# A change to a kernel

A Trainium2 kernel in raw Bass. Each change is traced through the code before it is run; then its result is given, and at the end why.

## The inputs

The reference program's inputs, by name, type and shape:

~~~text
L0_attn_x: float32 [16, 256, 128]
L0_attn_Wq: float32 [128, 128]
L0_attn_bq: float32 [128]
L0_attn_Wk: float32 [128, 128]
L0_attn_bk: float32 [128]
L0_attn_Wv: float32 [128, 128]
L0_attn_bv: float32 [128]
L0_attn_Wo: float32 [128, 128]
L0_attn_bo: float32 [128]
L0_attn_nrope_freq: float32 [1]
L0_ffn_W: float32 [128, 128]
L0_ffn_Wp: float32 [32, 128]
L0_ffn_bp: float32 [32]
L0_ffn_sim: float32 [32, 4]
L0_ffn_temp: float32 [1]
L0_ffn_Wd0: float32 [1, 128]
L0_ffn_Wu0: float32 [128, 1]
L0_ffn_Wd1: float32 [2, 128]
L0_ffn_Wu1: float32 [128, 2]
L0_ffn_Wd2: float32 [4, 128]
L0_ffn_Wu2: float32 [128, 4]
L0_ffn_Wd3: float32 [8, 128]
L0_ffn_Wu3: float32 [128, 8]
~~~

## The kernel

This version passes the check below. Parts that the changes do not touch are left out, as marked.

~~~python
import math
import numpy as np
import concourse.bass as bass
from concourse import mybir
from concourse.alu_op_type import AluOpType as ALU
from contextlib import ExitStack
F32 = mybir.dt.float32
BF16 = mybir.dt.bfloat16
F32R = mybir.dt.float32r
ACT = mybir.ActivationFunctionType
AX = mybir.AxisListType
B, T, E = 16, 256, 128
P = 128
HEADS, HD = 2, 64
ROT = 16
TILES = T // P
PAIRS = B // 2
PT = 2 * TILES
UNITS = 4
VW = E + 1
VT = HEADS * VW
STEPS = PAIRS + 4
RANKS = [1, 2, 4, 8]
EXPERTS = len(RANKS)
RANK = sum(RANKS)
FIRST = [sum(RANKS[:e]) for e in range(EXPERTS)]
PROJ = 32
RW = PROJ + 2 * RANK
ZW = RW + E
BANK = 512
ROWS = 4 * E + PROJ + 2
AT_BV, AT_BO, AT_BP, AT_TEMP, AT_FREQ = 2 * E, 3 * E, 4 * E, 4 * E + PROJ, 4 * E + PROJ + 1
QK_SCALE = HD ** -0.5
EPS = 1e-5
CLAMP_MAX = float(np.log(1.0 / 0.01))
BASE_SPAN, BASE_LOW = 3400.0, 8300.0
ANGLE_STEP = 2.0 * math.pi / (T - 1)
def layer(nc, x, w_attn, vectors, w_ffn, w_down, sim, out):
    x_d = x.rearrange("b (p j) d -> p b (j d)", j=TILES)
    out_d = out.rearrange("b (p j) d -> p b (j d)", j=TILES)
    ctx = ExitStack()
    with ctx:
        def sb(name, shape, dt=F32):
            return ctx.enter_context(nc.sbuf_tensor(name, shape, dt))
        def bank(name):
            return ctx.enter_context(nc.psum_tensor(name, [P, BANK], F32))
        def sem(name):
            return ctx.enter_context(nc.semaphore(name))
        ident, ident_r = sb("ident", [P, P]), sb("ident_r", [P, P], F32R)
        centre = sb("centre", [P, P])
        ones = sb("ones", [PROJ, PROJ])
        power, root = sb("power", [P, PT]), sb("root", [P, PT])
        eps, one, tiny = sb("eps", [P, PT]), sb("one", [P, PT]), sb("tiny", [P, PT])
        code, share = sb("code", [P, RANK]), sb("share", [P, RANK])
        w_raw, vec = sb("w_raw", [P, 4 * E]), sb("vec", [P, ROWS])
        w_qk, wo_c, turned = sb("w_qk", [P, 2 * E]), sb("wo_c", [P, E]), sb("turned", [P, 2 * P])
        w_up, w_low = sb("w_up", [P, 4 * E], F32R), sb("w_low", [P, 4 * E], F32R)
        bias_y, mean_w = sb("bias_y", [P, E]), sb("mean_w", [P, 4])
        ffn_raw, down_raw = sb("ffn_raw", [P, E + RANK]), sb("down_raw", [PROJ + RANK, E])
        w_mix, w_z = sb("w_mix", [P, ZW]), sb("w_z", [P, ZW])
        wu_raw = sb("wu_raw", [P, PT, 2, 16])
        wu_up, wu_low = sb("wu_up", [P, PT, E], F32R), sb("wu_low", [P, PT, E], F32R)
        sim_raw, sim_sq = sb("sim_raw", [PROJ, EXPERTS]), sb("sim_sq", [PROJ, EXPERTS])
        sim_n, sim_r, heat = sb("sim_n", [PROJ, EXPERTS]), sb("sim_r", [PROJ, RANK]), sb("heat", [PROJ, 2])
        bp_t, bias_b = sb("bp_t", [PROJ, P]), sb("bias_b", [P, RW])
        freq_c, pos, expo, inv_freq = sb("freq_c", [P, 4]), sb("pos", [P, TILES]), sb("expo", [P, ROT]), sb("inv_freq", [P, ROT])
        angle, waves = sb("angle", [P, 4, TILES, ROT]), sb("waves", [P, 2, TILES, ROT])
        cos_x, sin_x = sb("cos_x", [P, TILES, 4, 2, ROT]), sb("sin_x", [P, TILES, 4, 2, ROT])
        x_all, y_all = sb("x_all", [P, B * T]), sb("y_all", [P, PAIRS * PT, VW])
        v_all = sb("v_all", [P, B * TILES * VT])
        stats1, tmp1 = sb("stats1", [P, PT, 6]), sb("tmp1", [P, 3, PT])
        ve1, mean1, rs1, nm1 = sb("ve1", [P, 2, PT]), sb("mean1", [P, 2, PT]), sb("rs1", [P, 2, PT]), sb("nm1", [P, 2, PT])
        xn, xn_up, xn_low = sb("xn", [P, PT, E]), sb("xn_up", [P, PT, P], F32R), sb("xn_low", [P, PT, P], F32R)
        qk, turn, qk_t = sb("qk", [P, PT, 4, HD]), sb("turn", [P, 2, TILES * 4, 2, ROT]), sb("qk_t", [P, 2, 2, T])
        neg_max = sb("neg_max", [P, UNITS, TILES])
        probs, probs_t = sb("probs", [P, UNITS, TILES, T]), sb("probs_t", [P, UNITS, TILES, T])
        den = sb("den", [P, UNITS, TILES])
        sq_y, var_y, rsy = sb("sq_y", [P, PT, VW]), sb("var_y", [P, PT]), sb("rsy", [P, PT])
        stats2, tmp2, ve2 = sb("stats2", [P, PT, 6]), sb("tmp2", [P, 3, PT]), sb("ve2", [P, PT])
        std2, least2, eps2 = sb("std2", [P, PT]), sb("least2", [P, PT]), sb("eps2", [P, PT])
        x2_t, bias_s, route = sb("x2_t", [P, PT, P]), sb("bias_s", [P, PT, RW]), sb("route", [P, PT, RW])
        proj_sq, norm2, inv_norm = sb("proj_sq", [P, PT, PROJ]), sb("norm2", [P, PT]), sb("inv_norm", [P, PT])
        top, below, logit, expl = sb("top", [P, PT]), sb("below", [P, PT, RANK]), sb("logit", [P, PT, RANK]), sb("expl", [P, PT, RANK])
        total, key, key_top = sb("total", [P, PT]), sb("key", [P, PT, RANK]), sb("key_top", [P, PT])
        picked, gate = sb("picked", [P, PT, RANK]), sb("gate", [P, PT, RANK])
        gated, gated_t = sb("gated", [P, PT, 2, 16], F32R), sb("gated_t", [P, P], F32R)
        sq_z, var_z, rsz = sb("sq_z", [P, PT, E]), sb("var_z", [P, PT]), sb("rsz", [P, PT])
        ps_s0 = bank("ps_s0")
        ps_s1 = bank("ps_s1")
        ps_a = bank("ps_a")
        ps_b = bank("ps_b")
        ps_c = bank("ps_c")
        ps_d = bank("ps_d")
        ps_z0, ps_z1 = bank("ps_z0"), bank("ps_z1")
        ps_s = (ps_s0, ps_s1)
        unit_bank = (ps_a, ps_b, ps_c, ps_a)
        qkv_bank = (ps_b, ps_d, ps_c, ps_d)
        qkt_bank = (ps_s1, ps_c)
        ps_z = [z[:, 0:2 * ZW].rearrange("p (t c) -> p t c", t=2) for z in (ps_z0, ps_z1)]
        x_loaded, stored = sem("x_loaded"), sem("stored")
        vec_loaded, attn_loaded, ffn_loaded = sem("vec_loaded"), sem("attn_loaded"), sem("ffn_loaded")
        pool_consts, dve_consts = sem("pool_consts"), sem("dve_consts")
        fold_mm, turned_out, fold_link, w_up_ready, front_ready = (
            sem("fold_mm"), sem("turned_out"), sem("fold_link"), sem("w_up_ready"), sem("front_ready"))
# ... lines 105 to 107 left out
        heat_in, heat_ready, sim_norm = sem("heat_in"), sem("heat_ready"), sem("sim_norm")
        post_mm, post_dve, post_link = sem("post_mm"), sem("post_dve"), sem("post_link")
        link1, var1, pool1, rstd1 = sem("link1"), sem("var1"), sem("pool1"), sem("rstd1")
        xn_ready, xt_done, xt_out, xt_low = sem("xn_ready"), sem("xt_done"), sem("xt_out"), sem("xt_low")
# ... lines 112 to 119 left out
        squared, norm_ready, inv_norm_ready = sem("squared"), sem("norm_ready"), sem("inv_norm_ready")
        route_link, logits_ready, exps_ready, gated_ready = (
            sem("route_link"), sem("logits_ready"), sem("exps_ready"), sem("gated_ready"))
        dt_done, dt_out, z_done, varz, eps_z, rstdz = (
            sem("dt_done"), sem("dt_out"), sem("z_done"), sem("varz"), sem("eps_z"), sem("rstdz"))
        out_ready = sem("out_ready")
        def has(n):
            return 0 <= n < PAIRS
        def rows(n, t):
            return slice(n * PT * E + t * E, n * PT * E + (t + 1) * E)
        PASSES = range(-1, PAIRS + 2)
        block = ctx.enter_context(nc.Block())
# ... lines 132 to 148 left out
        def _(pool):
            pool.memset(ident[:, :], 0.0).then_inc(pool_consts, 1)
            pool.iota(pos[:, :], pattern=[[1, TILES]], base=0, channel_multiplier=TILES,
                      allow_small_or_imprecise_dtypes=True).then_inc(rope_link, 1)
            pool.iota(expo[:, :], pattern=[[1, ROT]], base=0, channel_multiplier=0,
                      allow_small_or_imprecise_dtypes=True).then_inc(rope_link, 1)
            pool.wait_ge(pool_consts, 1)
            pool.affine_select(out=ident[:, :], in_=ident[:, :], compare_op=ALU.not_equal, fill=1.0,
                               base=0, pattern=[[-1, P]], channel_multiplier=1).then_inc(pool_consts, 1)
            pool.memset(one[:, :], 1.0)
            pool.memset(eps[:, :], EPS)
            pool.memset(tiny[:, :], 1e-24)
            pool.memset(root[:, :], 0.5)
            pool.memset(power[:, :], -0.5).then_inc(pool_consts, 1)
            pool.memset(v_all[:, :].rearrange("p (t c) -> p t c", c=VW)[:, :, E:VW], 1.0)
            pool.memset(y_all[:, :, E:VW], (EPS * E) ** 0.5).then_inc(pool_consts, 1)
            pool.memset(wu_raw[:, :, :, :], 0.0)
            pool.memset(gated[:, :, :, :].bitcast(F32), 0.0)
            pool.memset(wu_up[:, :, :].bitcast(F32), 0.0)
            pool.memset(wu_low[:, :, :].bitcast(F32), 0.0).then_inc(pool_consts, 1)
            pool.wait_ge(pool_consts, 5)
            pool.tensor_copy(ident_r[:, :], ident[:, :]).then_inc(pool_consts, 1)
            def norm_rows(n):
                k = n % 2
                pool.wait_ge(var1, n + 1)
                pool.tensor_tensor(rs1[:, k, :], ve1[:, k, :], power[:, :], ALU.pow).then_inc(pool1, 1)
            def norm_shift(n):
                k = n % 2
                pool.wait_ge(pool1, 2 * n + 1)
                pool.tensor_tensor(nm1[:, k, :], mean1[:, k, :], rs1[:, k, :], ALU.mult).then_inc(pool1, 1)
                pool.wait_ge(pool1, 2 * n + 2)
                pool.tensor_tensor(nm1[:, k, :], nm1[:, k, :], one[:, :], ALU.add).then_inc(rstd1, 1)
            def rope(n, b):
                if n == 0 and b == 0:
# ... lines 183 to 195 left out
            def inverse_lengths(n):
                pool.wait_ge(norm_ready, n + 1)
                pool.tensor_tensor(inv_norm[:, :], norm2[:, :], power[:, :], ALU.pow).then_inc(inv_norm_ready, 1)
            def factors_y(n):
                pool.wait_ge(vary, 2 * n + 2)
                pool.tensor_tensor(rsy[:, :], var_y[:, :], power[:, :], ALU.pow).then_inc(rstdy, 1)
            def factors_z(n):
                pool.wait_ge(varz, n + 1)
                pool.tensor_tensor(var_z[:, :], var_z[:, :], eps2[:, :], ALU.add).then_inc(eps_z, 1)
                pool.wait_ge(eps_z, n + 1)
                pool.tensor_tensor(rsz[:, :], var_z[:, :], power[:, :], ALU.pow).then_inc(rstdz, 1)
            def deviation(n):
                pool.wait_ge(var2, n + 1)
                pool.tensor_tensor(std2[:, :], ve2[:, :], root[:, :], ALU.pow).then_inc(std_ready, 1)
            def scaled_guards(n):
                pool.tensor_tensor(eps2[:, :], ve2[:, :], eps[:, :], ALU.mult)
                pool.tensor_tensor(least2[:, :], ve2[:, :], tiny[:, :], ALU.mult).then_inc(least_ready, 1)
            norm_rows(0)
            norm_shift(0)
            pool.wait_ge(rope_link, 6)
            pool.tensor_tensor(inv_freq[:, :], freq_c[:, 3:4].to_broadcast([P, ROT]), expo[:, :], ALU.pow).then_inc(inv_ready, 1)
            for a in PASSES:
                if has(a - 2):
                    inverse_lengths(a - 2)
                if has(a - 1):
# ... lines 221 to 227 left out
                if a == 0:
                    pool.wait_ge(post_link, 2)
                    pool.tensor_tensor(sim_n[:, :], sim_sq[:, :], power[0:PROJ, 0:EXPERTS], ALU.pow).then_inc(sim_norm, 1)
                if has(a - 2):
# ... lines 232 to 239 left out
        def _(act):
            act.dma_start(vec[:, :], vectors.partition_broadcast(P)).then_inc(vec_loaded, 16)
            act.dma_start(ffn_raw[:, :], w_ffn).then_inc(ffn_loaded, 16)
            act.dma_start(down_raw[:, :], w_down).then_inc(ffn_loaded, 16)
            act.dma_start(sim_raw[:, :], sim).then_inc(ffn_loaded, 16)
            act.wait_ge(vec_loaded, 16)
            act.activation(freq_c[:, 1:2], vec[:, AT_FREQ:AT_FREQ + 1], ACT.Exp, scale=-1.0).then_inc(rope_link, 1)
            def turned_weights():
                act.wait_ge(fold_mm, 1)
                act.activation(turned[:, :], ps_z0[:, 0:2 * P], ACT.Copy).then_inc(turned_out, 1)
            def normalise_first():
                act.wait_ge(rstd1, 1)
                for t in range(PT):
                    act.activation(xn[:, t, :], x_all[:, rows(0, t)], ACT.Identity,
                                   bias=nm1[:, 0, t:t + 1], scale=rs1[:, 0, t:t + 1]).then_inc(xn_ready, 1)
            def normalise(n):
                for t in (2, 3):
                    act.activation(xn[:, t, :], x_all[:, rows(n, t)], ACT.Identity,
                                   bias=nm1[:, n % 2, t:t + 1], scale=rs1[:, n % 2, t:t + 1]).then_inc(xn_ready, 1)
            def rows_up(n):
                act.wait_ge(xt_done, n + 1)
                act.activation(xn_up[:, :, :].rearrange("p t c -> p (t c)"), ps_b[:, :], ACT.Copy).then_inc(xt_out, 1)
            def qk_copy(n, t):
                act.wait_ge(qkv_done, n * 4 + t + 1)
                act.activation(qk[:, t, :, :].rearrange("p g c -> p (g c)"), qkv_bank[t][:, 0:2 * E], ACT.Copy).then_inc(qk_out, 1)
            def v_copy(n, t):
                if n == 0 and t == 0:
                    act.wait_ge(pool_consts, 4)
                at = (n * PT + t) * VT
                act.activation(v_all[:, at:at + VT].rearrange("p (h c) -> p h c", h=HEADS)[:, :, 0:E],
                               qkv_bank[t][:, 2 * E:4 * E].rearrange("p (h c) -> p h c", h=HEADS), ACT.Copy).then_inc(v_out, 1)
            def qkt_copy(n, b):
                act.wait_ge(qkt_done, n * 2 + b + 1)
                act.activation(qk_t[:, b, :, :], qkt_bank[b][:, :].rearrange("p (a t) -> p a t", a=2), ACT.Copy).then_inc(qkt_out, 1)
            def exps(n, u):
                act.wait_ge(max_ready, n * 4 + u + 1)
                for j in range(TILES):
                    last = act.activation(probs[:, u, j, :], ps_s[u % 2][:, j * T:(j + 1) * T], ACT.Exp,
                                          bias=neg_max[:, u, j:j + 1])
                last.then_inc(probs_ready, 1)
            def probs_copy(n, u):
                act.wait_ge(pt_done, n * 4 + u + 1)
                act.activation(probs_t[:, u, :, :], unit_bank[u][:, :].rearrange("p (a t) -> p a t", a=TILES), ACT.Copy).then_inc(pt_out, 1)
            def variance_y(n, b):
                act.wait_ge(y_ready, n * 4 + 2 * b + 2)
                for t in (2 * b, 2 * b + 1):
                    last = act.activation(sq_y[:, t, :], y_all[:, n * PT + t, :], ACT.Square, scale=E ** -0.5,
                                          accum_out=var_y[:, t:t + 1])
                last.then_inc(vary, 1)
            def x2_copy(n):
                act.wait_ge(x2t_done, n + 1)
                act.activation(x2_t[:, :, :].rearrange("p t c -> p (t c)"), ps_s0[:, :], ACT.Copy).then_inc(x2t_out, 1)
            def squares(n):
                act.wait_ge(route_ready, 2 * n + 2)
                act.activation(proj_sq[:, :, :], route[:, :, 0:PROJ], ACT.Square).then_inc(squared, 1)
            def expert_exps(n):
                act.wait_ge(logits_ready, n + 1)
                act.activation(expl[:, :, :], logit[:, :, :], ACT.Exp).then_inc(exps_ready, 1)
            def gated_copy(n):
                act.wait_ge(dt_done, n + 1)
                act.activation(gated_t[:, :], ps_d[:, 0:P], ACT.Copy).then_inc(dt_out, 1)
            def variance_z(n):
                for t in range(PT):
                    act.wait_ge(z_done, n * 2 + t // 2 + 1)
                    last = act.activation(sq_z[:, t, :], ps_z[t // 2][:, t % 2, RW:ZW], ACT.Square, scale=E ** -0.5,
                                          accum_out=var_z[:, t:t + 1])
                last.then_inc(varz, 1)
# ... lines 307 to 366 left out
        def _(dve):
# ... lines 368 to 372 left out
            last.then_inc(dve_consts, 1)
            dve.wait_ge(pool_consts, 2)
            dve.tensor_scalar(centre[:, :], ident[:, :], -1.0 / E, None, ALU.add).then_inc(dve_consts, 1)
            links = {}
            def link(ins, chain, least=0):
                links[chain] = max(links.get(chain, 0), least) + 1
                ins.then_inc(chain, 1)
                dve.wait_ge(chain, links[chain])
            def stats(n, t):
                if t == 0:
                    dve.wait_ge(x_loaded, (n + 1) * 16)
                ins = dve.bn_stats(stats1[:, t, :], x_all[:, rows(n, t)])
                if t == PT - 1:
                    ins.then_inc(link1, 1)
            def gap(n):
                dve.wait_ge(link1, n * 3 + 1)
                dve.tensor_tensor(tmp1[:, 0, :], stats1[:, :, 1], stats1[:, :, 4], ALU.subtract).then_inc(link1, 1)
                dve.scalar_tensor_tensor(tmp1[:, 1, :], stats1[:, :, 2], EPS * E, stats1[:, :, 5], ALU.add, ALU.add)
            def mean(n):
                dve.wait_ge(link1, n * 3 + 2)
                dve.scalar_tensor_tensor(mean1[:, n % 2, :], tmp1[:, 0, :], -0.5, stats1[:, :, 4], ALU.mult, ALU.subtract)
                dve.scalar_tensor_tensor(tmp1[:, 2, :], tmp1[:, 0, :], 0.25, tmp1[:, 0, :], ALU.mult, ALU.mult).then_inc(link1, 1)
            def variance(n):
                dve.wait_ge(link1, n * 3 + 3)
                dve.scalar_tensor_tensor(ve1[:, n % 2, :], tmp1[:, 1, :], 1.0 / E, tmp1[:, 2, :], ALU.mult, ALU.add).then_inc(var1, 1)
            def normalise(n, half):
                if half == 0:
                    dve.wait_ge(rstd1, n + 1)
                for t in (2 * half, 2 * half + 1):
                    dve.tensor_scalar(xn[:, t, :], x_all[:, rows(n, t)], rs1[:, n % 2, t:t + 1], nm1[:, n % 2, t:t + 1],
                                      ALU.mult, ALU.add).then_inc(xn_ready, 1)
            def rows_low(n):
                dve.wait_ge(xt_out, n + 1)
                dve.tensor_tensor(xn_low[:, :, :].rearrange("p t c -> p (t c)"), ps_b[:, :],
                                  xn_up[:, :, :].rearrange("p t c -> p (t c)").bitcast(F32), ALU.subtract).then_inc(xt_low, 1)
            def row_max(n, u):
                dve.wait_ge(scores_done, n * 4 + u + 1)
                dve.tensor_reduce(neg_max[:, u, :], ps_s[u % 2][:, :].rearrange("p (j k) -> p j k", j=TILES),
                                  AX.X, ALU.max, negate=True).then_inc(max_ready, 1)
            def weights_sum(n, u):
                dve.wait_ge(pv_done, n * 4 + u + 1)
                dve.reciprocal(den[:, u, :], unit_bank[u][:, 0:TILES * VW].rearrange("p (j c) -> p j c", j=TILES)[:, :, E]).then_inc(den_ready, 1)
            def add_head(n, u, j):
                b, h = u // 2, u % 2
                if n == 0 and u == 0 and j == 0:
                    dve.wait_ge(pool_consts, 4)
                dve.wait_ge(den_ready, n * 4 + u + 1)
                y = y_all[:, n * PT + 2 * b + j, 0:E]
                ins = dve.scalar_tensor_tensor(y, unit_bank[u][:, j * VW:j * VW + E], den[:, u, j:j + 1],
                                               bias_y[:, :] if h == 0 else y, ALU.mult, ALU.add)
                if j == TILES - 1:
                    ins.then_inc(y_ready, 1)
            def residual_y(n, t):
                dve.wait_ge(rstdy, n + 1)
                dve.scalar_tensor_tensor(x_all[:, rows(n, t)], y_all[:, n * PT + t, 0:E], rsy[:, t:t + 1],
                                         x_all[:, rows(n, t)], ALU.mult, ALU.add).then_inc(x2_ready, 1)
            def stats_2(n, t):
                dve.wait_ge(x2_ready, n * 4 + t + 1)
                ins = dve.bn_stats(stats2[:, t, :], x_all[:, rows(n, t)])
                if t == PT - 1:
                    ins.then_inc(link2, 1)
            def gap_2(n):
                dve.wait_ge(link2, n * 3 + 1)
                dve.tensor_tensor(tmp2[:, 0, :], stats2[:, :, 1], stats2[:, :, 4], ALU.subtract).then_inc(link2, 1)
            def square_2(n):
                dve.wait_ge(link2, n * 3 + 2)
                dve.scalar_tensor_tensor(tmp2[:, 1, :], stats2[:, :, 2], EPS * E, stats2[:, :, 5], ALU.add, ALU.add)
                dve.scalar_tensor_tensor(tmp2[:, 2, :], tmp2[:, 0, :], 0.25, tmp2[:, 0, :], ALU.mult, ALU.mult).then_inc(link2, 1)
            def variance_2(n):
                dve.wait_ge(link2, n * 3 + 3)
                dve.scalar_tensor_tensor(ve2[:, :], tmp2[:, 1, :], 1.0 / E, tmp2[:, 2, :], ALU.mult, ALU.add).then_inc(var2, 1)
            def scaled_bias(n):
                dve.wait_ge(std_ready, n + 1)
                dve.tensor_tensor(bias_s[:, :, :], bias_b[:, :].unsqueeze(1).to_broadcast([P, PT, RW]),
                                  std2[:, :].unsqueeze(2).to_broadcast([P, PT, RW]), ALU.mult).then_inc(scaled, 1)
            def add_bias(n, k):
                dve.wait_ge(scaled, n + 1)
                dve.wait_ge(r_done, n * 2 + k + 1)
                dve.tensor_tensor(route[:, 2 * k:2 * k + 2, :], ps_z[k][:, :, 0:RW],
                                  bias_s[:, 2 * k:2 * k + 2, :], ALU.add).then_inc(route_ready, 1)
            def rank_wide(row):
                return row[:, :].unsqueeze(2).to_broadcast([P, PT, RANK])
            def top_logit(n):
                dve.wait_ge(route_ready, n * 2 + 2)
                dve.tensor_reduce(top[:, :], route[:, :, PROJ + RANK:RW], AX.X, ALU.max).then_inc(route_link, 1)
            def square_sum(n):
                dve.wait_ge(squared, n + 1)
                dve.tensor_reduce(norm2[:, :], proj_sq[:, :, :], AX.X, ALU.add).then_inc(route_link, 1)
            def length(n):
                dve.wait_ge(least_ready, n + 1)
                dve.wait_ge(route_link, n * 10 + 2)
                dve.tensor_tensor(norm2[:, :], norm2[:, :], least2[:, :], ALU.max).then_inc(norm_ready, 1)
            def below_top(n):
                dve.wait_ge(route_link, n * 10 + 1)
                dve.tensor_tensor(below[:, :, :], route[:, :, PROJ + RANK:RW], rank_wide(top), ALU.subtract).then_inc(route_link, 1)
            def keys(n):
                dve.wait_ge(route_link, n * 10 + 3)
                dve.scalar_tensor_tensor(key[:, :, :], below[:, :, :], 0.0,
                                         code[:, :].unsqueeze(1).to_broadcast([P, PT, RANK]), ALU.is_ge, ALU.mult).then_inc(route_link, 1)
            def top_key(n):
                dve.wait_ge(route_link, n * 10 + 4)
                dve.tensor_reduce(key_top[:, :], key[:, :, :], AX.X, ALU.max).then_inc(route_link, 1)
            def logits(n):
                dve.wait_ge(inv_norm_ready, n + 1)
                dve.tensor_tensor(logit[:, :, :], below[:, :, :], rank_wide(inv_norm), ALU.mult).then_inc(logits_ready, 1)
            def is_top(n):
                dve.wait_ge(route_link, n * 10 + 5)
                dve.tensor_tensor(key[:, :, :], key[:, :, :], rank_wide(key_top), ALU.is_equal).then_inc(route_link, 1)
            def shares(n):
                dve.wait_ge(exps_ready, n + 1)
                dve.tensor_tensor(expl[:, :, :], expl[:, :, :], share[:, :].unsqueeze(1).to_broadcast([P, PT, RANK]), ALU.mult).then_inc(route_link, 1)
            def pick(n):
                dve.wait_ge(route_link, n * 10 + 6)
                dve.tensor_tensor(picked[:, :, :], key[:, :, :], route[:, :, PROJ:PROJ + RANK], ALU.mult)
            def sum_exps(n):
                dve.wait_ge(route_link, n * 10 + 7)
                dve.tensor_reduce(total[:, :], expl[:, :, :], AX.X, ALU.add).then_inc(route_link, 1)
            def invert_sum(n):
                dve.wait_ge(route_link, n * 10 + 8)
                dve.reciprocal(total[:, :], total[:, :]).then_inc(route_link, 1)
            def gates(n):
                dve.wait_ge(route_link, n * 10 + 9)
                dve.tensor_tensor(gate[:, :, :], picked[:, :, :], rank_wide(total), ALU.mult).then_inc(route_link, 1)
            def gates_up(n):
                dve.wait_ge(route_link, n * 10 + 10)
                dve.tensor_copy(gated[:, :, 0, 0:RANK], gate[:, :, :]).then_inc(gated_ready, 1)
            def gates_low(n):
                dve.wait_ge(gated_ready, n * 2 + 1)
                dve.tensor_tensor(gated[:, :, 1, 0:RANK], gate[:, :, :], gated[:, :, 0, 0:RANK].bitcast(F32),
                                  ALU.subtract).then_inc(gated_ready, 1)
            def residual_z(n, t):
                if t == 0:
                    dve.wait_ge(rstdz, n + 1)
                dve.scalar_tensor_tensor(x_all[:, rows(n, t)], ps_z[t // 2][:, t % 2, RW:ZW], rsz[:, t:t + 1],
                                         x_all[:, rows(n, t)], ALU.mult, ALU.add).then_inc(out_ready, 1)
            def later_weights(part):
                if part == 0:
                    dve.wait_ge(ffn_loaded, 48)
                    dve.wait_ge(pool_consts, 6)
                    link(dve.tensor_tensor(sim_sq[:, :], sim_raw[:, :], sim_raw[:, :], ALU.mult), post_link)
                    dve.tensor_copy(wu_raw[:, :, :, 0:RANK].rearrange("p t h c -> p (t h) c"),
                                    ffn_raw[:, E:E + RANK].unsqueeze(1).to_broadcast([P, 2 * PT, RANK])).then_inc(post_dve, 1)
                elif part == 1:
                    dve.wait_ge(post_mm, 1)
                    link(dve.tensor_scalar(sim_sq[:, :], ps_z1[0:PROJ, P:P + EXPERTS], 1e-24, None, ALU.max), post_link)
                    dve.tensor_copy(bp_t[:, :], ps_z1[0:PROJ, 0:P])
                    dve.tensor_copy(w_mix[:, RW:ZW], ps_z0[:, 0:E])
                    dve.tensor_copy(w_mix[:, 0:PROJ + RANK], ps_z0[:, E:E + PROJ + RANK]).then_inc(post_dve, 1)
                elif part == 2:
                    dve.wait_ge(post_mm, 2)
                    for t in range(PT):
                        rr = slice(32 * t, 32 * t + 32)
                        last = dve.tensor_copy(wu_up[rr, t, :], ps_z0[rr, 0:E])
                    link(last, post_link)
                    for t in range(PT):
                        rr = slice(32 * t, 32 * t + 32)
                        last = dve.tensor_tensor(wu_low[rr, t, :], ps_z0[rr, 0:E], wu_up[rr, t, :].bitcast(F32), ALU.subtract)
                    last.then_inc(post_dve, 1)
                elif part == 3:
                    dve.wait_ge(sim_norm, 1)
                    dve.wait_ge(heat_ready, 1)
                    link(dve.tensor_tensor(sim_n[:, :], sim_raw[:, :], sim_n[:, :], ALU.mult), post_link)
                    for x_, r in enumerate(RANKS):
                        last = dve.tensor_scalar(sim_r[:, FIRST[x_]:FIRST[x_] + r], sim_n[:, x_:x_ + 1].to_broadcast([PROJ, r]),
                                                 heat[:, 0:1], None, ALU.mult)
                    last.then_inc(post_dve, 1)
                elif part == 4:
                    dve.wait_ge(post_mm, 3)
                    dve.tensor_copy(bias_b[:, PROJ + RANK:RW], ps_z1[:, RANK:2 * RANK])
                    dve.tensor_copy(bias_b[:, 0:PROJ], vec[:, AT_BP:AT_BP + PROJ])
                    dve.tensor_copy(w_mix[:, PROJ + RANK:RW], ps_z1[:, 0:RANK]).then_inc(post_dve, 1)
                else:
                    dve.wait_ge(post_mm, 4)
                    dve.tensor_copy(w_z[:, :], ps_z0[:, 0:ZW]).then_inc(post_dve, 1)
            for t in range(PT):
                stats(0, t)
# ... lines 549 to 552 left out
            links[rope_link] = 3
            link(dve.tensor_scalar(freq_c[:, 2:3], freq_c[:, 1:2], 1.0, None, ALU.add), rope_link)
            link(dve.reciprocal(freq_c[:, 2:3], freq_c[:, 2:3]), rope_link)
            dve.tensor_scalar(expo[:, :], expo[:, :], -1.0 / ROT, None, ALU.mult)
            link(dve.tensor_scalar(freq_c[:, 3:4], freq_c[:, 2:3], BASE_SPAN, BASE_LOW, ALU.mult, ALU.add), rope_link)
            dve.wait_ge(attn_loaded, 16)
            link(dve.tensor_reduce(mean_w[:, 0:1], w_raw[:, 3 * E:4 * E], AX.X, ALU.add), fold_link)
            link(dve.tensor_scalar(mean_w[:, 0:1], mean_w[:, 0:1], 1.0 / E, None, ALU.mult), fold_link)
            link(dve.tensor_scalar(wo_c[:, :], w_raw[:, 3 * E:4 * E], mean_w[:, 0:1], None, ALU.subtract), fold_link)
            dve.wait_ge(fold_mm, 2)
            link(dve.scalar_tensor_tensor(w_qk[:, :], vec[:, 0:2 * E], 1.0 / E, ps_a[:, 0:2 * E], ALU.mult, ALU.add), fold_link)
            dve.tensor_scalar(w_up[:, 0:E], w_qk[:, 0:E], QK_SCALE, None, ALU.mult)
            dve.tensor_copy(w_up[:, E:2 * E], w_qk[:, E:2 * E]).then_inc(w_up_ready, 1)
            dve.wait_ge(w_up_ready, 1)
            dve.scalar_tensor_tensor(w_low[:, 0:E], w_qk[:, 0:E], QK_SCALE, w_up[:, 0:E].bitcast(F32), ALU.mult, ALU.subtract)
            dve.tensor_tensor(w_low[:, E:2 * E], w_qk[:, E:2 * E], w_up[:, E:2 * E].bitcast(F32), ALU.subtract)
            dve.wait_ge(fold_mm, 3)
            folded = ((slice(2 * E, 3 * E), ps_z1[:, 0:E]), (slice(3 * E, 4 * E), ps_z0[:, 0:E]))
            for cols, src in folded:
                last = dve.tensor_copy(w_up[:, cols], src)
            last.then_inc(w_up_ready, 1)
            dve.wait_ge(w_up_ready, 2)
            for cols, src in folded:
                last = dve.tensor_tensor(w_low[:, cols], src, w_up[:, cols].bitcast(F32), ALU.subtract)
            last.then_inc(front_ready, 1)
            rows_low(0)
# ... lines 579 to 604 left out
            for a in PASSES:
# ... lines 606 to 608 left out
                if nxt and a >= 0:
                    rows_low(a + 1)
                if done:
                    top_logit(a - 2)
                    square_sum(a - 2)
                if now:
                    row_max(a, 0)
                if done:
                    length(a - 2)
                if last_:
                    weights_sum(a - 1, 3)
                if done:
                    below_top(a - 2)
                if last_:
# ... lines 623 to 628 left out
                if a == 1:
                    later_weights(5)
                if done:
                    keys(a - 2)
                if has(a + 3):
                    stats(a + 3, 0)
                if done:
                    top_key(a - 2)
                    logits(a - 2)
                    is_top(a - 2)
                if has(a + 3):
                    stats(a + 3, 1)
                    stats(a + 3, 2)
                if done:
                    shares(a - 2)
                    pick(a - 2)
                if has(a + 3):
                    stats(a + 3, 3)
                if done:
                    sum_exps(a - 2)
                if last_:
                    residual_y(a - 1, 0)
                if done:
                    invert_sum(a - 2)
                if has(a + 3):
                    gap(a + 3)
                if done:
                    gates(a - 2)
                if has(a + 3):
                    mean(a + 3)
                if done:
                    gates_up(a - 2)
                if has(a + 3):
                    variance(a + 3)
                if done:
                    gates_low(a - 2)
                if now:
                    row_max(a, 2)
                if last_:
                    residual_y(a - 1, 1)
                    residual_y(a - 1, 2)
                if now:
                    row_max(a, 3)
                    weights_sum(a, 0)
                if a == 0:
                    later_weights(2)
                if last_:
                    stats_2(a - 1, 0)
# ... lines 677 to 698 left out
                if far:
                    normalise(a + 2, 0)
                if done:
                    residual_z(a - 2, 0)
                    residual_z(a - 2, 1)
                    residual_z(a - 2, 2)
                if done:
                    residual_z(a - 2, 3)
                if now:
# ... lines 708 to 723 left out
        def _(pe):
            def turn_x(n):
                pe.wait_ge(xn_ready, 4 * n + 4)
                if n >= 2:
                    pe.wait_ge(y_ready, 4 * (n - 2) + 2)
                elif n == 1:
                    pe.wait_ge(v_out, 1)
                for t in range(PT):
                    last = pe.transpose(ps_b[:, t * P:(t + 1) * P], xn[:, t, :], ident[:, :])
                last.then_inc(xt_done, 1)
            def project_qkv(n, t, bank_free):
                pe.wait_ge(xt_low, n + 1)
                pe.wait_ge(*bank_free)
                q = qkv_bank[t]
                pe.matmul(q[:, :], xn_low[:, t, :], w_up[:, :], start=True, stop=False)
                pe.matmul(q[:, :], xn_up[:, t, :], w_low[:, :], start=False, stop=False)
                pe.matmul(q[:, :], xn_up[:, t, :], w_up[:, :], start=False, stop=True).then_inc(qkv_done, 1)
            def turn_qk(n, b, bank_free):
                pe.wait_ge(rope_done, n * 2 + b + 1)
                pe.wait_ge(*bank_free)
                for a_ in range(2):
                    for j in range(TILES):
                        last = pe.transpose(qkt_bank[b][:, a_ * T + j * P:a_ * T + (j + 1) * P],
                                            qk[:, 2 * b + j, 2 * a_:2 * a_ + 2, :].rearrange("p g c -> p (g c)"), ident[:, :])
                last.then_inc(qkt_done, 1)
            def scores(n, b, bank_free):
                pe.wait_ge(qkt_out, n * 2 + b + 1)
                pe.wait_ge(*bank_free)
                for j in range(TILES):
                    for h in range(HEADS):
                        r = slice(h * HD, (h + 1) * HD)
                        last = pe.matmul(ps_s[h][:, j * T:(j + 1) * T], qk_t[r, b, 0, j * P:(j + 1) * P],
                                         qk_t[r, b, 1, :], start=True, stop=True)
                        if j == TILES - 1:
                            last.then_inc(scores_done, 1)
            def turn_probs(n, u, bank_free):
                pe.wait_ge(probs_ready, n * 4 + u + 1)
                pe.wait_ge(*bank_free)
                for i in range(TILES):
                    for j in range(TILES):
                        last = pe.transpose(unit_bank[u][:, i * T + j * P:i * T + (j + 1) * P],
                                            probs[:, u, j, i * P:(i + 1) * P], ident[:, :])
                last.then_inc(pt_done, 1)
            def weigh(n, u):
                b, h = u // 2, u % 2
                pe.wait_ge(pt_out, n * 4 + u + 1)
                for j in range(TILES):
                    for i in range(TILES):
                        at = (n * PT + 2 * b + i) * VT + h * VW
                        last = pe.matmul(unit_bank[u][:, j * VW:(j + 1) * VW], probs_t[:, u, i, j * P:(j + 1) * P],
                                         v_all[:, at:at + VW], start=(i == 0), stop=(i == TILES - 1))
                last.then_inc(pv_done, 1)
            def turn_x2(n):
                pe.wait_ge(x2_ready, 4 * n + 4)
                if has(n + 1):
                    pe.wait_ge(probs_ready, 4 * (n + 1) + 3)
                else:
                    pe.wait_ge(x2t_out, n)
                for t in range(PT):
                    last = pe.transpose(ps_s0[:, t * P:(t + 1) * P], x_all[:, rows(n, t)], ident[:, :])
                last.then_inc(x2t_done, 1)
            def project_z(n, k):
                if n == 0:
                    pe.wait_ge(post_dve, 6)
                else:
                    pe.wait_ge(out_ready, 4 * (n - 1) + 2 * k + 2)
                pe.wait_ge(x2t_out, n + 1)
                for t in range(2):
                    last = pe.matmul(ps_z[k][:, t, :], x2_t[:, 2 * k + t, :], w_z[:, :], start=(t == 0), stop=False,
                                     skip_group_check=True)
                last.then_inc(r_done, 1)
            def turn_gated(n, bank_free):
                pe.wait_ge(gated_ready, 2 * n + 2)
                pe.wait_ge(*bank_free)
                pe.transpose(ps_d[:, 0:P].bitcast(F32R), gated[:, :, :, :].rearrange("p t h c -> p (t h c)"),
                             ident_r[:, :]).then_inc(dt_done, 1)
            def low_rank(n):
                pe.wait_ge(dt_out, n + 1)
                for k in range(2):
                    for wu in (wu_up, wu_low):
                        last = pe.matmul(ps_z[k][:, :, RW:ZW], gated_t[:, :], wu[:, 2 * k:2 * k + 2, :],
                                         start=False, stop=True, skip_group_check=True)
                    last.then_inc(z_done, 1)
            def later_weights(part):
                if part == 0:
                    pe.wait_ge(post_link, 1)
                    pe.wait_ge(front_ready, 1)
                    pe.matmul(ps_z1[0:PROJ, P:P + EXPERTS], ones[:, :], sim_sq[:, :], start=True, stop=True)
                    pe.transpose(ps_z1[0:PROJ, 0:P], vec[:, AT_BP:AT_BP + PROJ], ident[:, :])
                    pe.matmul(ps_z0[:, 0:E], ffn_raw[:, 0:E], centre[:, :], start=True, stop=True)
                    pe.transpose(ps_z0[:, E:E + PROJ + RANK], down_raw[:, :],
                                 ident[0:PROJ + RANK, 0:PROJ + RANK]).then_inc(post_mm, 1)
                elif part == 1:
                    pe.wait_ge(post_dve, 2)
                    pe.matmul(ps_z0[:, 0:E], wu_raw[:, :, :, :].rearrange("p t h c -> p (t h c)"), centre[:, :],
                              start=True, stop=True).then_inc(post_mm, 1)
                elif part == 2:
                    pe.wait_ge(post_dve, 4)
                    pe.matmul(ps_z1[:, 0:RANK], down_raw[0:PROJ, :], sim_r[:, :], start=True, stop=True)
                    pe.matmul(ps_z1[:, RANK:2 * RANK], bp_t[:, :], sim_r[:, :], start=True, stop=True).then_inc(post_mm, 1)
                else:
                    pe.wait_ge(post_dve, 5)
                    pe.matmul(ps_z0[:, 0:ZW], centre[:, :], w_mix[:, :], start=True, stop=True).then_inc(post_mm, 1)
            pe.wait_ge(dve_consts, 2)
            pe.wait_ge(attn_loaded, 16)
            pe.matmul(ps_z0[:, 0:P], w_raw[:, 2 * E:3 * E], centre[:, :], start=True, stop=True)
            pe.wait_ge(vec_loaded, 16)
            pe.transpose(ps_z0[:, P:2 * P], vec[:, AT_BV:AT_BV + E], ident[:, :]).then_inc(fold_mm, 1)
            pe.matmul(ps_a[:, 0:2 * E], centre[:, :], w_raw[:, 0:2 * E], start=True, stop=True).then_inc(fold_mm, 1)
            pe.wait_ge(turned_out, 1)
            pe.wait_ge(fold_link, 3)
            pe.matmul(ps_z1[:, 0:E], turned[0:HD, 0:P], wo_c[0:HD, :], start=True, stop=True)
            pe.matmul(ps_z0[:, 0:E], turned[HD:2 * HD, 0:P], wo_c[HD:2 * HD, :], start=True, stop=True)
            pe.matmul(ps_s0[:, 0:E], turned[:, P:2 * P], wo_c[:, :], start=True, stop=True).then_inc(fold_mm, 1)
            turn_x(0)
            pe.wait_ge(front_ready, 1)
            for a in PASSES:
                now, nxt, last_, done = has(a), has(a + 1), has(a - 1), has(a - 2)
                if now:
                    turn_qk(a, 1, (y_ready, 4 * (a - 1) + 3) if last_ else (v_out, 3))
# ... lines 844 to 855 left out
                if a == 0:
                    later_weights(1)
                if done:
                    turn_gated(a - 2, (v_out, 4 * (a + 1) + 2) if nxt else (v_out, 4 * PAIRS) if now else (dt_out, a - 2))
                if now:
                    weigh(a, 0)
                if done:
                    low_rank(a - 2)
                if now:
# ... lines 865 to 891 left out
def kernel(**inputs):
    import concourse.bacc as bacc
    from concourse.bass_utils import run_bass_kernel_spmd
    def attn(n):
        return np.asarray(inputs["L0_attn_" + n])
    def ffn(n):
        return np.asarray(inputs["L0_ffn_" + n])
# ... lines 899 to 907 left out
    args = [nc.dram_tensor(name, a.shape, mybir.dt.from_np(a.dtype), kind="ExternalInput").ap() for name, a in arrays.items()]
    out = nc.dram_tensor("out", (B, T, E), F32, kind="ExternalOutput").ap()
# ... lines 910 to 913 left out
~~~

## The check

Each version is built for the chip and then run in the instruction-level simulator with its race detector on. The run must end, and the outputs must be finite and agree with the reference within bounds. A version can fail by a data race, a semaphore race, a deadlock, NaN or inf, wrong values, a read of memory that it has not written, or a refusal by the build. The simulator fills memory that was never written with NaN and refuses most reads of bytes that still belong to an earlier tile.

## Change 1, to the kernel above

~~~diff
--- before.py
+++ after.py
@@ -25,6 +25,7 @@
 RANK = sum(RANKS)
 FIRST = [sum(RANKS[:e]) for e in range(EXPERTS)]
 PROJ = 32
+LANE = P // PT
 RW = PROJ + 2 * RANK
 ZW = RW + E
 BANK = 512
@@ -46,7 +47,7 @@
             return ctx.enter_context(nc.psum_tensor(name, [P, BANK], F32))
         def sem(name):
             return ctx.enter_context(nc.semaphore(name))
-        ident, ident_r = sb("ident", [P, P]), sb("ident_r", [P, P], F32R)
+        ident = sb("ident", [P, P])
         centre = sb("centre", [P, P])
         ones = sb("ones", [PROJ, PROJ])
         power, root = sb("power", [P, PT]), sb("root", [P, PT])
@@ -58,8 +59,7 @@
         bias_y, mean_w = sb("bias_y", [P, E]), sb("mean_w", [P, 4])
         ffn_raw, down_raw = sb("ffn_raw", [P, E + RANK]), sb("down_raw", [PROJ + RANK, E])
         w_mix, w_z = sb("w_mix", [P, ZW]), sb("w_z", [P, ZW])
-        wu_raw = sb("wu_raw", [P, PT, 2, 16])
-        wu_up, wu_low = sb("wu_up", [P, PT, E], F32R), sb("wu_low", [P, PT, E], F32R)
+        wu_raw, wu_z = sb("wu_raw", [P, PT, LANE]), sb("wu_z", [P, PT, E])
         sim_raw, sim_sq = sb("sim_raw", [PROJ, EXPERTS]), sb("sim_sq", [PROJ, EXPERTS])
         sim_n, sim_r, heat = sb("sim_n", [PROJ, EXPERTS]), sb("sim_r", [PROJ, RANK]), sb("heat", [PROJ, 2])
         bp_t, bias_b = sb("bp_t", [PROJ, P]), sb("bias_b", [P, RW])
@@ -82,8 +82,8 @@
         proj_sq, norm2, inv_norm = sb("proj_sq", [P, PT, PROJ]), sb("norm2", [P, PT]), sb("inv_norm", [P, PT])
         top, below, logit, expl = sb("top", [P, PT]), sb("below", [P, PT, RANK]), sb("logit", [P, PT, RANK]), sb("expl", [P, PT, RANK])
         total, key, key_top = sb("total", [P, PT]), sb("key", [P, PT, RANK]), sb("key_top", [P, PT])
-        picked, gate = sb("picked", [P, PT, RANK]), sb("gate", [P, PT, RANK])
-        gated, gated_t = sb("gated", [P, PT, 2, 16], F32R), sb("gated_t", [P, P], F32R)
+        picked = sb("picked", [P, PT, RANK])
+        gated, gated_t = sb("gated", [P, PT, LANE]), sb("gated_t", [P, P])
         sq_z, var_z, rsz = sb("sq_z", [P, PT, E]), sb("var_z", [P, PT]), sb("rsz", [P, PT])
         ps_s0 = bank("ps_s0")
         ps_s1 = bank("ps_s1")
@@ -162,12 +162,10 @@
             pool.memset(power[:, :], -0.5).then_inc(pool_consts, 1)
             pool.memset(v_all[:, :].rearrange("p (t c) -> p t c", c=VW)[:, :, E:VW], 1.0)
             pool.memset(y_all[:, :, E:VW], (EPS * E) ** 0.5).then_inc(pool_consts, 1)
-            pool.memset(wu_raw[:, :, :, :], 0.0)
-            pool.memset(gated[:, :, :, :].bitcast(F32), 0.0)
-            pool.memset(wu_up[:, :, :].bitcast(F32), 0.0)
-            pool.memset(wu_low[:, :, :].bitcast(F32), 0.0).then_inc(pool_consts, 1)
+            pool.memset(wu_raw[:, :, :], 0.0)
+            pool.memset(gated[:, :, :], 0.0)
+            pool.memset(wu_z[:, :, :], 0.0).then_inc(pool_consts, 1)
             pool.wait_ge(pool_consts, 5)
-            pool.tensor_copy(ident_r[:, :], ident[:, :]).then_inc(pool_consts, 1)
             def norm_rows(n):
                 k = n % 2
                 pool.wait_ge(var1, n + 1)
@@ -460,46 +458,39 @@
                 dve.tensor_reduce(norm2[:, :], proj_sq[:, :, :], AX.X, ALU.add).then_inc(route_link, 1)
             def length(n):
                 dve.wait_ge(least_ready, n + 1)
-                dve.wait_ge(route_link, n * 10 + 2)
+                dve.wait_ge(route_link, n * 9 + 2)
                 dve.tensor_tensor(norm2[:, :], norm2[:, :], least2[:, :], ALU.max).then_inc(norm_ready, 1)
             def below_top(n):
-                dve.wait_ge(route_link, n * 10 + 1)
+                dve.wait_ge(route_link, n * 9 + 1)
                 dve.tensor_tensor(below[:, :, :], route[:, :, PROJ + RANK:RW], rank_wide(top), ALU.subtract).then_inc(route_link, 1)
             def keys(n):
-                dve.wait_ge(route_link, n * 10 + 3)
+                dve.wait_ge(route_link, n * 9 + 3)
                 dve.scalar_tensor_tensor(key[:, :, :], below[:, :, :], 0.0,
                                          code[:, :].unsqueeze(1).to_broadcast([P, PT, RANK]), ALU.is_ge, ALU.mult).then_inc(route_link, 1)
             def top_key(n):
-                dve.wait_ge(route_link, n * 10 + 4)
+                dve.wait_ge(route_link, n * 9 + 4)
                 dve.tensor_reduce(key_top[:, :], key[:, :, :], AX.X, ALU.max).then_inc(route_link, 1)
             def logits(n):
                 dve.wait_ge(inv_norm_ready, n + 1)
                 dve.tensor_tensor(logit[:, :, :], below[:, :, :], rank_wide(inv_norm), ALU.mult).then_inc(logits_ready, 1)
             def is_top(n):
-                dve.wait_ge(route_link, n * 10 + 5)
+                dve.wait_ge(route_link, n * 9 + 5)
                 dve.tensor_tensor(key[:, :, :], key[:, :, :], rank_wide(key_top), ALU.is_equal).then_inc(route_link, 1)
             def shares(n):
                 dve.wait_ge(exps_ready, n + 1)
                 dve.tensor_tensor(expl[:, :, :], expl[:, :, :], share[:, :].unsqueeze(1).to_broadcast([P, PT, RANK]), ALU.mult).then_inc(route_link, 1)
             def pick(n):
-                dve.wait_ge(route_link, n * 10 + 6)
+                dve.wait_ge(route_link, n * 9 + 6)
                 dve.tensor_tensor(picked[:, :, :], key[:, :, :], route[:, :, PROJ:PROJ + RANK], ALU.mult)
             def sum_exps(n):
-                dve.wait_ge(route_link, n * 10 + 7)
+                dve.wait_ge(route_link, n * 9 + 7)
                 dve.tensor_reduce(total[:, :], expl[:, :, :], AX.X, ALU.add).then_inc(route_link, 1)
             def invert_sum(n):
-                dve.wait_ge(route_link, n * 10 + 8)
+                dve.wait_ge(route_link, n * 9 + 8)
                 dve.reciprocal(total[:, :], total[:, :]).then_inc(route_link, 1)
             def gates(n):
-                dve.wait_ge(route_link, n * 10 + 9)
-                dve.tensor_tensor(gate[:, :, :], picked[:, :, :], rank_wide(total), ALU.mult).then_inc(route_link, 1)
-            def gates_up(n):
-                dve.wait_ge(route_link, n * 10 + 10)
-                dve.tensor_copy(gated[:, :, 0, 0:RANK], gate[:, :, :]).then_inc(gated_ready, 1)
-            def gates_low(n):
-                dve.wait_ge(gated_ready, n * 2 + 1)
-                dve.tensor_tensor(gated[:, :, 1, 0:RANK], gate[:, :, :], gated[:, :, 0, 0:RANK].bitcast(F32),
-                                  ALU.subtract).then_inc(gated_ready, 1)
+                dve.wait_ge(route_link, n * 9 + 9)
+                dve.tensor_tensor(gated[:, :, 0:RANK], picked[:, :, :], rank_wide(total), ALU.mult).then_inc(gated_ready, 1)
             def residual_z(n, t):
                 if t == 0:
                     dve.wait_ge(rstdz, n + 1)
@@ -508,10 +499,10 @@
             def later_weights(part):
                 if part == 0:
                     dve.wait_ge(ffn_loaded, 48)
-                    dve.wait_ge(pool_consts, 6)
+                    dve.wait_ge(pool_consts, 5)
                     link(dve.tensor_tensor(sim_sq[:, :], sim_raw[:, :], sim_raw[:, :], ALU.mult), post_link)
-                    dve.tensor_copy(wu_raw[:, :, :, 0:RANK].rearrange("p t h c -> p (t h) c"),
-                                    ffn_raw[:, E:E + RANK].unsqueeze(1).to_broadcast([P, 2 * PT, RANK])).then_inc(post_dve, 1)
+                    dve.tensor_copy(wu_raw[:, :, 0:RANK],
+                                    ffn_raw[:, E:E + RANK].unsqueeze(1).to_broadcast([P, PT, RANK])).then_inc(post_dve, 1)
                 elif part == 1:
                     dve.wait_ge(post_mm, 1)
                     link(dve.tensor_scalar(sim_sq[:, :], ps_z1[0:PROJ, P:P + EXPERTS], 1e-24, None, ALU.max), post_link)
@@ -521,12 +512,8 @@
                 elif part == 2:
                     dve.wait_ge(post_mm, 2)
                     for t in range(PT):
-                        rr = slice(32 * t, 32 * t + 32)
-                        last = dve.tensor_copy(wu_up[rr, t, :], ps_z0[rr, 0:E])
-                    link(last, post_link)
-                    for t in range(PT):
-                        rr = slice(32 * t, 32 * t + 32)
-                        last = dve.tensor_tensor(wu_low[rr, t, :], ps_z0[rr, 0:E], wu_up[rr, t, :].bitcast(F32), ALU.subtract)
+                        rr = slice(LANE * t, LANE * (t + 1))
+                        last = dve.tensor_copy(wu_z[rr, t, :], ps_z0[rr, 0:E])
                     last.then_inc(post_dve, 1)
                 elif part == 3:
                     dve.wait_ge(sim_norm, 1)
@@ -656,12 +643,7 @@
                     gates(a - 2)
                 if has(a + 3):
                     mean(a + 3)
-                if done:
-                    gates_up(a - 2)
-                if has(a + 3):
                     variance(a + 3)
-                if done:
-                    gates_low(a - 2)
                 if now:
                     row_max(a, 2)
                 if last_:
@@ -793,17 +775,15 @@
                                      skip_group_check=True)
                 last.then_inc(r_done, 1)
             def turn_gated(n, bank_free):
-                pe.wait_ge(gated_ready, 2 * n + 2)
+                pe.wait_ge(gated_ready, n + 1)
                 pe.wait_ge(*bank_free)
-                pe.transpose(ps_d[:, 0:P].bitcast(F32R), gated[:, :, :, :].rearrange("p t h c -> p (t h c)"),
-                             ident_r[:, :]).then_inc(dt_done, 1)
+                pe.transpose(ps_d[:, 0:P], gated[:, :, :].rearrange("p t c -> p (t c)"), ident[:, :]).then_inc(dt_done, 1)
             def low_rank(n):
                 pe.wait_ge(dt_out, n + 1)
                 for k in range(2):
-                    for wu in (wu_up, wu_low):
-                        last = pe.matmul(ps_z[k][:, :, RW:ZW], gated_t[:, :], wu[:, 2 * k:2 * k + 2, :],
-                                         start=False, stop=True, skip_group_check=True)
-                    last.then_inc(z_done, 1)
+                    r = slice(2 * k * LANE, 2 * (k + 1) * LANE)
+                    pe.matmul(ps_z[k][:, :, RW:ZW], gated_t[r, :], wu_z[r, 2 * k:2 * k + 2, :],
+                              start=False, stop=True, skip_group_check=True).then_inc(z_done, 1)
             def later_weights(part):
                 if part == 0:
                     pe.wait_ge(post_link, 1)
@@ -815,7 +795,7 @@
                                  ident[0:PROJ + RANK, 0:PROJ + RANK]).then_inc(post_mm, 1)
                 elif part == 1:
                     pe.wait_ge(post_dve, 2)
-                    pe.matmul(ps_z0[:, 0:E], wu_raw[:, :, :, :].rearrange("p t h c -> p (t h c)"), centre[:, :],
+                    pe.matmul(ps_z0[:, 0:E], wu_raw[:, :, :].rearrange("p t c -> p (t c)"), centre[:, :],
                               start=True, stop=True).then_inc(post_mm, 1)
                 elif part == 2:
                     pe.wait_ge(post_dve, 4)
~~~

### Trace

1. Hunks in order.
 - `LANE = P // PT` is new; PT = 4, so LANE = 32.
 - `ident_r` is dropped. `wu_raw` becomes [P, 4, 32] and `wu_z` [P, 4, 128] fp32 replaces `wu_up`/`wu_low`.
 - `gate` is dropped; `gated` becomes [P, 4, 32] fp32 and `gated_t` [P, 128] fp32.
 - Pool: the memsets are rewritten and the sixth `pool_consts` increment goes.
 - DVE route chain: base n*10 becomes n*9. `gates` writes `gated` and increments `gated_ready` once; `gates_up` and `gates_low` go.
 - DVE `later_weights`: part 0 waits 5; part 2 loses one link on `post_link`.
 - Pass loop: `gates_up`/`gates_low` calls go, so `variance` directly follows `mean`.
 - PE: `turn_gated` waits n + 1 and transposes in fp32; `low_rank` uses 64-row slices, one matmul per bank ps_z0/ps_z1; part 1 of the weights uses the new view.

2. `pool_consts` count: memset of `ident` 1, `affine_select` 2, memset of `power` 3, `y_all` 4, `wu_z` 5. Printed waits are 1, 2, 4, 5 and 5; the former 6 is now 5. The increment to 5 sits on the `wu_z` memset, after the `wu_raw` and `gated` memsets. Do those two have coverage? Consecutive Pool instructions are not a barrier between cores, as the Trainium skill warns in "GPSIMD Engine Reference". However, each core runs its own share in order, and the `wu_z` instruction completes only when all eight cores finish it, so the earlier memsets are complete at 5. The printed waits are all satisfiable.

3. Route counter, n = 0: `top_logit` 1, `square_sum` 2, `below_top` 3, `keys` 4, `top_key` 5, `is_top` 6, `shares` 7, `sum_exps` 8, `invert_sum` 9. `gates` adds nothing to this counter. For n = 1 the values run 10 to 18, and for n = 7 they run 64 to 72. The waits: `length` 9n+2, `below_top` 9n+1, `keys` +3, `top_key` +4, `is_top` +5, `pick` +6, `sum_exps` +7, `invert_sum` +8, `gates` +9. Each names the increment of its producer. At n = 7, `gates` waits for 72, which `invert_sum(7)` supplies. `pick` has no increment, but it precedes `sum_exps` and `invert_sum` on strict-FIFO VectorE, so value 9n+9 lies behind it. The numbers agree.

4. Does losing the increment on `gates` expose its reads of `picked` and `total`? The next writers are `pick(n+1)` and `sum_exps(n+1)`, on the same FIFO engine, one whole pass later. They wait for counts from instructions issued after `gates(n)`: 9(n+1)+6 and 9(n+1)+7. Those increments come from later VectorE instructions, so `gates(n)` has completed. `residual_z(n)` also stands between, waiting `rstdz`, whose chain goes back through `varz`, `z_done`, `dt_out`, `dt_done` and `gated_ready` to `gates(n)` itself.

5. `gated` across engines: the write of `gates(n+1)` against PE's transpose of n. `residual_z(n, 0)` with `rstdz >= n+1` precedes it on DVE, and that value needs the transpose (`dt_done`), copy (`dt_out`) and `low_rank` (`z_done`). The write-after-read is ordered. For the read side, `turn_gated` waits `gated_ready >= n+1`, with one increment per n: 1 at n = 0, 4 at n = 3, 8 at n = 7. No stale `2 * n + 2` remains in printed lines.

6. Who writes columns 15 to 31 of each lane in `gated`? `gates` fills 0:15. The zero memset fills all 32. DVE's part 0 wait of 5 places DVE after it, and PE learns of DVE through `gated_ready`. All 128 transposed columns are defined and finite.

7. Transpose types: input `gated` fp32, identity `ident` fp32, output `ps_d[:, 0:P]` fp32. `ident` is complete before PE starts, since `dve_consts >= 2` follows `centre`, made from `ident` after `pool_consts >= 2`. `gated_copy` has `gated_t` as a legal fp32 destination. `gated_t` is overwritten by copy n+1 only after `dt_done` n+1, which PE reaches after the matmuls of `low_rank(n)`, and matmuls complete in program order.

8. Weights: `wu_raw[:, :, 0:RANK]` is [128, 4, 15] from a broadcast source of the same shape. PE part 1 flattens it to 128 columns, so row 32t+c of ps_z0 holds the centred row c, and zero for c ≥ 15. DVE part 2 copies rows 32t:32t+32 into `wu_z[rr, t, :]`: t = 0 gives 0:32, t = 1 gives 32:64, t = 3 gives 96:128. Source and destination partitions match. The memset precedes through the part 0 wait. Off-diagonal blocks stay zero.

9. `post_link`: the part 2 link goes. Fixed waits are PE's 1 (part 0's link) and Pool's 2 (part 1's link). `link` counts with its own dictionary, so a later call waits for the real total, 3 at part 3. `post_dve` still rises once per part; the last increment of part 2 sits on the fourth copy. `project_z(0)` waits `post_dve` 6, so `wu_z` is complete before `low_rank(0)`. The calls at lines 579 to 604 are left out; nothing printed ties a fixed number to the removed link.

10. `low_rank`, k = 0: r = 0:64, weights `gated_t[0:64, :]`, moving `wu_z[0:64, 0:2, :]`, 256 columns. Rows 0:32 contribute to t = 0 and rows 32:64 to t = 1. k = 1: r = 64:128, `wu_z[64:128, 2:4, :]`, giving t = 2 and 3. Do skipped rows carry anything? For t in {0, 1}, rows 64:128 are zero in `wu_z`, so no term is lost. Each product appears once; formerly the high/low halves summed to the same product.

11. PSUM: `project_z` starts the bank with t = 0 and overwrites t = 1 through clear bits; ZW = 190, so 380 columns fit the 512 of a bank. Both halves have bits set, so `start=False` adds. Could half-array tiles collide? The Trainium skill, in "PSUM — Partial Sum Buffer", reports an error for two row tiles writing one bank and quadrant. Here row tile 0 writes ps_z0 and row tile 64 writes ps_z1, two different banks. The latest writer of either bank, `project_z`, uses all rows, and PE's wait for `dt_out` follows its own transpose through `dt_done`, so every earlier matmul into either bank, from either row tile, is complete. Both operands start at the same partition, 0 or 64, which are legal row positions. `z_done` rises once per k, to 2n+1 and 2n+2, as `variance_z` needs.

12. Moving `variance` next to `mean`: it still waits `link1 >= 3n+3`, supplied by the last op of `mean`. Only a short stall results.

13. Weighing: memory shrinks, and the products go from split F32R to fp32. Every changed count matches its increments. The riskiest new access is the pair of half-height accumulating matmuls in `low_rank`; `r = slice(2 * k * LANE, 2 * (k + 1) * LANE)` together with separate banks `ps_z[k]` and PE's wait for `dt_out` closes it. The forecast is a pass.

Verdict before the run: it passes the check (chance of passing: 93 in 100).

### Result

The version passed the check. It also gave the right result on a Trainium2 chip.

## Why change 1 passed

A near version failed with a data race:

~~~text
RaceCondition: Single-core race (core 0)
READ(power) without proper synchronization with prior op WRITE(power) which is Pool instruction #14, but this READ is only synchronized with Pool instructions through #9.
Prior Instruction I-100 :  PL Memset out=[dt.float32@power_set:[[4, 128], [1, 4]]] mode=Const constant=3204448256  update:S[pool_consts]++1
Current Instruction I-107 :  PL TensorTensor wait:S[var1]>=1 out=[dt.float32@rs1_set:[[8, 128], [1, 4]]] in=[dt.float32@ve1_set:[[8, 128], [1, 4]], dt.float32@power_set:[[4, 128], [1, 4]]] op=AluOpType.pow  update:S[pool1]++1
~~~

From that version to this one:

~~~diff
--- before.py
+++ after.py
@@ -166,4 +166,5 @@
             pool.memset(gated[:, :, :], 0.0)
             pool.memset(wu_z[:, :, :], 0.0).then_inc(pool_consts, 1)
+            pool.wait_ge(pool_consts, 5)
             def norm_rows(n):
                 k = n % 2
~~~

The easiest place to break was Pool's own wait. The change deletes `pool.tensor_copy(ident_r[:, :], ident[:, :])`, the instruction directly after `pool.wait_ge(pool_consts, 5)`, so the wait looks orphaned. It still guards the constants for Pool's later reads.

In the code, the `power` memset raises `pool_consts` to 3, the `y_all` memset to 4 and the `wu_z` memset to 5. `norm_rows(0)` then reads `power[:, :]`, and its own wait, `var1`, does not cover that write.

The near version lacks exactly this wait. Its message names the pair: I-100, the Memset of `power` with `S[pool_consts]++1`, and I-107, the TensorTensor pow with `wait:S[var1]>=1`, synchronised with Pool only through #9 while the memset is #14. The #9 probably comes from DVE's `pool_consts` wait of 2, carried by `var1`.

The deciding rule, that a Pool read of what an earlier Pool instruction wrote needs a wait or an explicit drain that shows that write complete, is what the message points to. The Trainium skill's "GPSIMD Engine Reference" demands that wait where a different core wrote the partitions. Here both operands start at partition 0, so whether the near version harms a chip is not run. The other counts hold: `route_link` gains 9 per trip, `gated_ready` 1, and `low_rank` puts its two row halves in separate banks.

The trace in hindsight. The forecast was right. Steps 3, 5 and 10 close the changed counts and the row slices soundly. Step 2 comes nearest to the real risk, but tests the value 5 only for the `wu_raw` and `gated` memsets. It never asks what Pool's own wait protects once the copy behind it is gone, namely `power`.

Step 2 is also false in "Printed waits are 1, 2, 4, 5 and 5": the wait for 4 stands twice, in `v_copy` and in `add_head`, so six are printed.

Step 9 leaves lines 579 to 604 open; the pass settles that no removed link was needed there. The chip result settles the doubt over the row tiles in step 11.

To carry over. When an instruction behind a same-engine Pool wait is removed, list every later Pool read of the constants written before that wait, and check whether another wait covers their completion before treating it as spare.
